# A change to a kernel

A Trainium2 kernel in Tile for eight cores. Each change is traced through the code before it is run; then its result is given, and at the end why.

## The reference

~~~python
import numpy as np
import jax
import jax.numpy as jnp
def _softmax(x, axis=-1):
    return jax.nn.softmax(x, axis=axis)
def _gelu(x):
    return jax.nn.gelu(x, approximate=True)
def _silu(x):
    return jax.nn.silu(x)
def _sigmoid(x):
    return jax.nn.sigmoid(x)
def _layernorm(x, axis=-1, eps=1e-5):
    m = jnp.mean(x, axis=axis, keepdims=True)
    v = jnp.var(x, axis=axis, keepdims=True)
    return (x - m) / jnp.sqrt(v + eps)
def _scatter_add(tgt, idx, src, axis=0):
    return tgt.at[idx].add(src)
def _segment_sum(src, seg, n):
    return jax.ops.segment_sum(src, seg, n)
kernel_name = 'mk_adj_preln_d2_adj_512_cae5a0'
def setup_float32(seed: int = 0):
    np.random.seed(seed)
    _w = jnp.asarray
    def _rec_inputs():
        import jax
        import jax.numpy as jnp
        _gk = jax.random.key(0)
        x = -0.0002928 + 1 * jax.random.normal(jax.random.fold_in(_gk, 1), (4096, 512), jnp.float32)
        _w = (1.0 + jnp.arange(4096, dtype=jnp.float32)) ** -0.5
        _w = _w / _w.mean()
        _pij = jnp.clip(0.000976562 * _w[:, None] * _w[None, :], 0.0, 1.0)
        _a = jax.random.uniform(jax.random.fold_in(_gk, 2), (4096, 4096)) < _pij
        _af = _a.astype(jnp.float32)
        adj = _af
        return x, adj
    x, adj = _rec_inputs()
    def _L0_gnn_setup():
        import jax, jax.numpy as jnp
        import numpy as np
        N = 8192
        D_IN = 512
        D_OUT = 512
        NEG_BIG = -9000000000000000.0
        key = jax.random.key(0)
        kx, ka, kw, kb, kn, ke = jax.random.split(key, 6)
        x = jax.random.normal(kx, (N, D_IN), dtype=jnp.float32)
        adj = (jax.random.uniform(ka, (N, N)) > 0.9).astype(jnp.float32)
        stdv = 1.0 / np.sqrt(D_OUT)
        weight = jax.random.uniform(kw, (D_IN, D_OUT), minval=-stdv, maxval=stdv, dtype=jnp.float32)
        bias = jax.random.uniform(kb, (D_OUT,), minval=-stdv, maxval=stdv, dtype=jnp.float32)
        node_w = jax.random.uniform(kn, (D_IN, 1), minval=-1.0, maxval=1.0, dtype=jnp.float32)
        stdv_e = 1.0 / np.sqrt(D_IN)
        edge_w = jax.random.uniform(ke, (D_IN, D_IN), minval=-stdv_e, maxval=stdv_e, dtype=jnp.float32)
        return {'x': x, 'adj': adj, 'weight': weight, 'bias': bias, 'node_w': node_w, 'edge_w': edge_w}
    _L0_gnn_all = _L0_gnn_setup()
    _L0_gnn_in = {k: v for k, v in _L0_gnn_all.items() if k in ('weight', 'bias', 'node_w', 'edge_w', )}
    del _L0_gnn_all
    def _L1_gnn_setup():
        import jax, jax.numpy as jnp
        import numpy as np
        N, IN_DIM, H, D = (4096, 512, 8, 64)
        NEG = -1000000000.0
        key = jax.random.key(0)
        k1, k2, k3, k4, k5, k6 = jax.random.split(key, 6)
        data = jax.random.normal(k1, (N, IN_DIM), dtype=jnp.float32)
        r = jax.random.uniform(k2, (N, N), dtype=jnp.float32)
        connectivity = jnp.where(r < 0.05, 0.0, NEG).astype(jnp.float32)
        lim_w = float(np.sqrt(6.0 / (IN_DIM + H * D)))
        W = jax.random.uniform(k3, (H * D, IN_DIM), jnp.float32, -lim_w, lim_w)
        b = jnp.zeros((H * D,), jnp.float32)
        lim_p = float(np.sqrt(6.0 / (H * D + 1)))
        src_proj = jax.random.uniform(k4, (1, H, D), jnp.float32, -lim_p, lim_p)
        trg_proj = jax.random.uniform(k5, (1, H, D), jnp.float32, -lim_p, lim_p)
        return {'data': data, 'connectivity': connectivity, 'W': W, 'b': b, 'src_proj': src_proj, 'trg_proj': trg_proj}
    _L1_gnn_all = _L1_gnn_setup()
    _L1_gnn_in = {k: v for k, v in _L1_gnn_all.items() if k in ('W', 'b', 'src_proj', 'trg_proj', )}
    del _L1_gnn_all
    return {
        "x": x,
        "adj": adj,
        "L0_gnn_weight": _L0_gnn_in["weight"],
        "L0_gnn_bias": _L0_gnn_in["bias"],
        "L0_gnn_node_w": _L0_gnn_in["node_w"],
        "L0_gnn_edge_w": _L0_gnn_in["edge_w"],
        "L1_gnn_W": _L1_gnn_in["W"],
        "L1_gnn_b": _L1_gnn_in["b"],
        "L1_gnn_src_proj": _L1_gnn_in["src_proj"],
        "L1_gnn_trg_proj": _L1_gnn_in["trg_proj"],
    }
def reference_float32(x, adj, L0_gnn_weight, L0_gnn_bias, L0_gnn_node_w, L0_gnn_edge_w, L1_gnn_W, L1_gnn_b, L1_gnn_src_proj, L1_gnn_trg_proj):
    import jax
    import jax.numpy as jnp
    def _L0_gnn_ref(x, adj, weight, bias, node_w, edge_w):
        import jax, jax.numpy as jnp
        import numpy as np
        N = 8192
        D_IN = 512
        D_OUT = 512
        NEG_BIG = -9000000000000000.0
        node_att = jax.nn.softmax(x @ node_w, axis=0)
        h = x @ edge_w
        e = h @ h.T
        e = jnp.where(adj > 0, e, NEG_BIG)
        edge_att = jax.nn.softmax(e, axis=1)
        combined_att = node_att * edge_att
        support = x @ weight
        output = adj * combined_att @ support
        return output + bias
    def _L1_gnn_ref(data, connectivity, W, b, src_proj, trg_proj):
        import jax, jax.numpy as jnp
        import numpy as np
        N, IN_DIM, H, D = (4096, 512, 8, 64)
        NEG = -1000000000.0
        data1 = (data @ W.T + b).reshape(N, H, D)
        src = jnp.einsum('nhd,xhd->nh', data1, src_proj)
        trg = jnp.einsum('nhd,xhd->nh', data1, trg_proj)
        e = src.T[:, :, None] + trg.T[:, None, :]
        e = jnp.where(e >= 0, e, 0.01 * e)
        e = e + connectivity[None, :, :]
        scores = jax.nn.softmax(e, axis=-1)
        out = jnp.einsum('hnm,hmd->hnd', scores, data1.transpose(1, 0, 2))
        out = out.transpose(1, 0, 2).reshape(N, H * D)
        return out
    h = jnp.maximum(_layernorm(x, axis=-1), 0.0)
    x = x + _L0_gnn_ref(h, adj, L0_gnn_weight, L0_gnn_bias, L0_gnn_node_w, L0_gnn_edge_w)
    h = jnp.maximum(_layernorm(x, axis=-1), 0.0)
    x = x + _L1_gnn_ref(h, adj, L1_gnn_W, L1_gnn_b, L1_gnn_src_proj, L1_gnn_trg_proj)
    return x
def setup_inputs():
    return {k: jnp.asarray(v).astype(jnp.bfloat16) for k, v in setup_float32(0).items()}
def reference(**inputs):
    out = reference_float32(**{k: v.astype(jnp.float32) for k, v in inputs.items()})
    return jax.tree.map(lambda v: v.astype(jnp.bfloat16), out)
~~~

## The kernel

This version passes the check below.

~~~python
from contextlib import ExitStack
import concourse.bass as bass
from concourse import mybir
from concourse.masks import make_identity
F32 = mybir.dt.float32
U32 = mybir.dt.uint32
BF = mybir.dt.bfloat16
ALU = mybir.AluOpType
ACTF = mybir.ActivationFunctionType
AX = mybir.AxisListType
ENG = mybir.EngineType
PSUM = bass.MemoryType.PSUM
GROUPS = [list(range(8))]
P = 128
N = 4096
D = 512
NB = 4
NEG_BIG = -9.0e15
H = 8
VW = 65
NH = 4
NA = 2
ONE = NA * VW
TOFF = H * VW + 2
VROW = TOFF + 2 * H
ACW = (NH + NA) * VW + 1
EARLY = 24
LATE = 6
LAST = 3
LIM = 20.0
def hcol(hd):
    return hd * VW + (hd >= NA)
def input_shard_spec():
    return {
        "x": (("core_a", "core_b", "hbm"), None),
        "adj": (("core_a", "core_b", "hbm"), None),
    }
def kernel(tc, ins, outs):
    nc = tc.nc
    with ExitStack() as top:
        top.enter_context(tc.manual_schedule(engines={ENG.PE, ENG.Activation, ENG.DVE, ENG.Pool, ENG.SP}))
        body(tc, nc, ins, outs[0], top)
def body(tc, nc, ins, out, top):
    V, A, G, T, S = nc.vector, nc.scalar, nc.gpsimd, nc.tensor, nc.sync
    x, adj = ins["x"], ins["adj"]
    et_dram = nc.dram_tensor("et_dram", [P, 32, NB * P], BF)
    keep = top.enter_context(tc.tile_pool(name="keep", bufs=1))
    ident = keep.tile([P, P], BF, name="ident")
    identf = keep.tile([P, P], F32, name="identf")
    onesf = keep.tile([P, P], F32, name="onesf")
    nhalf = keep.tile([P, NB], F32, name="nhalf")
    x1 = keep.tile([P, NB, D], F32, name="x1")
    wt = keep.tile([P, NB, D], BF, name="wt")
    wst = keep.tile([P, NB, 16], BF, name="wst")
    cst = keep.tile([P, 16], F32, name="cst")
    b1r = keep.tile([P, D], BF, name="b1r")
    natt = keep.tile([P, NB], F32, name="natt")
    lg_mine = keep.tile([P, NB], F32, name="lg_mine")
    gam = keep.tile([P, H, D], BF, name="gam")
    gcol = keep.tile([P, NB, H], F32, name="gcol")
    bet = [keep.tile([P, 8, H], F32, name=f"bet{c}") for c in range(NB)]
    vall = [keep.tile([P, 8, VROW], BF, name=f"vall{c}") for c in range(NB)]
    vm = [keep.tile([P, VROW], BF, name=f"vm{c}") for c in range(NB)]
    stm = keep.tile([P, NB], F32, name="stm")
    ets = [keep.tile([P, 8, NB * P], BF, name="ets0")]
    hT1_last = keep.tile([P, NB, P], BF, name="hT1_last")
    prj = {}
    sfx = [""]
    ok = keep.tile([1, 1], mybir.dt.int32, name="ok")
    def project_front(b, pool):
        st = pool.tile([P, 6], F32, tag="st1", name=f"st1{b}{sfx[0]}")
        V.bn_stats(st[:], x1[:, b, :])
        mv1 = pool.tile([P, 2], F32, tag="mv1", name=f"mv1{b}{sfx[0]}")
        V.bn_aggr(mv1[:], st[:])
        ve1 = pool.tile([P, 1], F32, tag="ve1", name=f"ve1{b}{sfx[0]}")
        V.tensor_scalar(ve1[:], mv1[:, 1:2], 1e-5, None, ALU.add)
        rs1 = pool.tile([P, 1], F32, tag="rs1", name=f"rs1{b}{sfx[0]}")
        G.tensor_tensor(rs1[:], ve1[:], nhalf[:, 0:1], ALU.pow)
        prj[b] = (mv1, rs1)
    def value_bias(b, op):
        G.tensor_tensor(x1[:, b, :], x1[:, b, :], b1r[:], op)
    def project_norm(b, pool):
        mv1, rs1 = prj[b]
        nm1 = pool.tile([P, 1], F32, tag="nm1", name=f"nm1{b}{sfx[0]}")
        V.tensor_scalar(nm1[:], mv1[:, 0:1], rs1[:, 0:1], -1.0, ALU.mult, ALU.mult)
        h1 = pool.tile([P, D], BF, tag="h1", name=f"h1{b}{sfx[0]}", bufs=1)
        A.activation(h1[:], x1[:, b, :], ACTF.Relu, bias=nm1[:, 0:1], scale=rs1[:, 0:1])
        prj[b] = h1
        if not sfx[0] and b < NB - 1:
            value_bias(b, ALU.add)
    def project_h1t(b, pool, ps):
        pt = ps.tile([P, NB, P], BF, tag="tr", name=f"pt1{b}{sfx[0]}")
        for k in range(NB):
            T.transpose(pt[:, k, :], prj[b][:, k * P:(k + 1) * P], ident[:])
        hT1 = pool.tile([P, NB, P], BF, tag="hT1", name=f"hT1{b}{sfx[0]}", bufs=1) if b < NB - 1 else hT1_last
        V.tensor_copy(hT1[:], pt[:])
        prj[b] = hT1
    def project_mm(b, pool, ps):
        hT1 = prj[b]
        pst = ps.tile([P, 16], F32, tag="tr", name=f"pst{b}{sfx[0]}")
        for k in range(NB):
            T.matmul(pst[:], hT1[:, k, :], wst[:, k, :], start=(k == 0), stop=(k == NB - 1))
        sts = pool.tile([P, 16], F32, tag="sts", name=f"sts{b}{sfx[0]}")
        V.tensor_tensor(sts[:], pst[:], cst[:], ALU.add)
        gb = pool.tile([P, H], BF, tag="gb", name=f"gb{b}{sfx[0]}")
        A.activation(gb[:], sts[:, 0:8], ACTF.Exp, scale=-0.99)
        dt_ = pool.tile([P, H], F32, tag="dt", name=f"dt{b}{sfx[0]}")
        A.activation(dt_[:], sts[:, 8:16], ACTF.Exp, scale=0.01)
        prj[b] = (hT1, sts, gb, dt_)
    def project_pd(b, ps):
        hT1, sts, gb, dt_ = prj[b]
        pd = ps.tile([P, D], F32, tag="acc", name=f"pd{b}{sfx[0]}")
        for k in range(NB):
            T.matmul(pd[:], hT1[:, k, :], wt[:, k, :], start=(k == 0), stop=(k == NB - 1))
        prj[b] = (pd, sts, gb, dt_)
    def project_gam(b, pool, ps):
        gb = prj[b][2]
        pg = ps.tile([P, H, P], BF, tag="tr", name=f"pg{b}")
        for hd in range(H):
            T.transpose(pg[:, hd, :], gb[:, hd:hd + 1].to_broadcast([P, P]), ident[:])
        V.tensor_copy(gam[:, :, b * P:(b + 1) * P], pg[:])
        V.tensor_copy(gcol[:, b, :], gb[:])
    def project_payload(b, pool, act=False):
        pd, sts, gb, dt_ = prj[b]
        pv = pd[:].rearrange("p (h w) -> p h w", w=64)
        for lo, hi in ((0, NA), (NA, H)):
            vv = vm[b][:, hcol(lo):hcol(lo) + (hi - lo) * VW].rearrange("p (h w) -> p h w", w=VW)
            if act:
                for hd in range(lo, hi):
                    A.activation(vv[:, hd - lo, 0:64], pv[:, hd], ACTF.Identity, scale=dt_[:, hd:hd + 1])
            else:
                V.tensor_tensor(vv[:, :, 0:64], pv[:, lo:hi], dt_[:, lo:hi].unsqueeze(2).to_broadcast([P, hi - lo, 64]), ALU.mult)
            V.tensor_copy(vv[:, :, 64], dt_[:, lo:hi])
        V.tensor_copy(vm[b][:, TOFF:VROW].bitcast(F32), sts[:, 8:16])
        V.tensor_reduce(stm[:, b:b + 1], sts[:], AX.X, ALU.max, apply_absolute_value=True)
    def beta(c):
        A.activation(bet[c][:], vall[c][:, :, TOFF:VROW].bitcast(F32), ACTF.Exp, scale=0.99)
    class Item:
        def __init__(self, g, n, lo, hi, pool):
            self.g, self.n, self.lo, self.hi, self.pool = g, n, lo, hi, pool
            self.c, self.r = n // 8, n % 8
            self.sl = slice(lo * P, hi * P)
            self.wd = (hi - lo) * P
        def place(self, k):
            self.w, self.p, self.e = wts[k % len(wts)], pts[k % len(pts)], ets[self.c]
        def hinge(self, k):
            self.place(k)
            bt = bet[self.c][:, self.r, :]
            for i in range(NH):
                hd = self.g * NH + i
                if i < NA:
                    A.activation(self.w[:, i, 0:self.wd], gam[:, hd, self.sl], ACTF.Relu, bias=bt[:, hd:hd + 1], scale=-1.0)
                else:
                    V.tensor_scalar(self.w[:, i, 0:self.wd], gam[:, hd, self.sl], bt[:, hd:hd + 1], None, ALU.max)
        def mul(self):
            def one(eng, a, b):
                eng.tensor_tensor(self.p[:, a:b, 0:self.wd], self.w[:, a:b, 0:self.wd], self.e[:, self.r, self.sl].unsqueeze(1).to_broadcast([P, b - a, self.wd]), ALU.mult)
            if self.pool == "all":
                one(G, 0, NH)
            elif self.pool == "one":
                one(G, 0, 1)
                one(V, 1, NH)
            elif self.pool == "half":
                one(G, 0, NA)
                one(V, NA, NH)
            else:
                one(V, 0, NH)
        def mm(self):
            c, r, g = self.c, self.r, self.g
            h0 = g * NH
            for ib in range(self.lo, self.hi):
                a = accs[g][ib]
                cw = NA * VW + (g == 0)
                T.matmul(a[:, NH * VW:NH * VW + cw], self.e[:, r, ib * P:(ib + 1) * P], vall[c][:, r, hcol(h0):hcol(h0) + cw], start=((g, ib) not in started), stop=False, skip_group_check=True)
                started.add((g, ib))
                for i in range(NH):
                    hd = h0 + i
                    T.matmul(a[:, i * VW:(i + 1) * VW], self.p[:, i, (ib - self.lo) * P:(ib - self.lo + 1) * P], vall[c][:, r, hcol(hd):hcol(hd) + VW], start=False, stop=False, skip_group_check=True)
    class Early(Item):
        def place(self, k):
            self.w = gT_all[1][:, 4 + k % 4, :].rearrange("p (h i) -> p h i", h=NH)
            self.p = room(k).rearrange("p (h i) -> p h i", h=NH)
            self.e = ets[0] if self.c == 0 else gT[:].rearrange("p f k i -> p (f k) i")
    started = set()
    early = {"n": 0, "prev": None, "mm": []}
    rooms = {}
    def room(k):
        if 6 <= k < 14:
            t = (k - 6) // 4
            if t not in rooms:
                rooms[t] = pb.tile([P, 2048], F32, tag="es", name=f"room{t}")
            q = (k - 6) % 4
            return rooms[t][:, q * 512:(q + 1) * 512].bitcast(BF)
        if 14 <= k < 18:
            if 2 not in rooms:
                rooms[2] = pat.tile([P, N], BF, tag="at", name="room2")
            return rooms[2][:, (k - 14) * 1024:(k - 13) * 1024]
        k -= 0 if k < 6 else 12
        return gT_all[k // 8][:, k % 8, :]
    def eitem(cnt=1, pool="half"):
        for _ in range(cnt):
            it = None
            k = early["n"]
            if k < EARLY:
                it = Early(k // 16, k % 16, 0, 2, pool)
                it.hinge(k)
                early["n"] += 1
            if early["prev"] is not None:
                early["prev"].mul()
                early["mm"].append(early["prev"])
            early["prev"] = it
    def emm(cnt):
        for it in early["mm"][:cnt]:
            it.mm()
        del early["mm"][:cnt]
    cc_ctx = ExitStack()
    late_ctx = ExitStack()
    with ExitStack() as ab:
        gat = ab.enter_context(tc.tile_pool(name="gat", bufs=1))
        pat = ab.enter_context(tc.tile_pool(name="pat", bufs=2))
        ps = ab.enter_context(tc.tile_pool(name="ps", bufs=2, space=PSUM))
        e_ctx = ExitStack()
        pse = e_ctx.enter_context(tc.tile_pool(name="pse", bufs=2, space=PSUM, side="right"))
        gT_all = [gat.tile([P, 8, NB * 256], BF, name=f"gT_all{i}") for i in range(2)]
        sup_all = [gat.tile([P, 8, 2 * D + 8 * (1 - i)], BF, name=f"sup_all{i}") for i in range(2)]
        gT = gat.tile([P, 2, NB, 256], BF, name="gT")
        bufs4 = [gT_all[0], gT_all[1], sup_all[0], sup_all[1]]
        ats = {}
        ctx_pa = ExitStack()
        ph = ctx_pa.enter_context(tc.tile_pool(name="ph", bufs=1))
        pa = ctx_pa.enter_context(tc.tile_pool(name="pa", bufs=1))
        hT = [ph.tile([P, NB, 256], BF, name=f"hT{i}") for i in range(2)]
        sup = [ph.tile([P, 2 * D + 8 * (1 - i)], BF, name=f"sup{i}") for i in range(2)]
        xin = pa.tile([P, NB, D], BF, name="xin")
        xv = x[:, :].rearrange("(b p) d -> p b d", p=P)
        S.dma_start(xin[:, 0:2, :], xv[:, 0:2, :])
        S.dma_start(xin[:, 2:4, :], xv[:, 2:4, :])
        warm = pa.tile([P, D], BF, name="warm")
        V.memset(warm[:], 0.0)
        V.memset(onesf[:], 1.0)
        for b in range(NB):
            V.memset(vm[b][:, ONE:ONE + 1], 1.0)
            V.memset(vm[b][:, TOFF - 1:TOFF], 0.0)
        V.memset(nhalf[:], -0.5)
        make_identity(nc, ident[:])
        make_identity(nc, identf[:])
        nw = pa.tile([P, NB], BF, name="nw")
        b0_bc = pa.tile([P, D], BF, name="b0_bc")
        b1c = pa.tile([P, NB], BF, name="b1c")
        spj = pa.tile([P, NB], BF, name="spj")
        tpj = pa.tile([P, NB], BF, name="tpj")
        w0 = pa.tile([P, NB, D], BF, name="w0")
        ew = pa.tile([P, NB, D], BF, name="ew")
        w1 = pa.tile([P, NB, D], BF, name="w1")
        def wload(t, name):
            S.dma_start(t[:], ins[name][:, :].rearrange("(c p) d -> p c d", p=P))
        ats[0] = pat.tile([P, N], BF, tag="at", name="at0")
        with nc.allow_non_contiguous_dma(reason="tiny column loads"):
            wload(w1, "L1_gnn_W")
            wload(ew, "L0_gnn_edge_w")
            S.dma_start(nw[:], ins["L0_gnn_node_w"][:, :].rearrange("(c p) o -> p (c o)", p=P))
            wload(w0, "L0_gnn_weight")
            S.dma_start(b1c[:], ins["L1_gnn_b"][:].rearrange("(c p) -> p c", p=P))
            S.dma_start(spj[:], ins["L1_gnn_src_proj"][:, :, :].rearrange("o h d -> (o h d)").rearrange("(c p) -> p c", p=P))
            S.dma_start(tpj[:], ins["L1_gnn_trg_proj"][:, :, :].rearrange("o h d -> (o h d)").rearrange("(c p) -> p c", p=P))
            S.dma_start(b0_bc[:], ins["L0_gnn_bias"][:].unsqueeze(0).to_broadcast([P, D]))
            S.dma_start(ats[0][:], adj[0:P, :])
        pw = pse.tile([P, 1024], F32, tag="e", name="pw")
        for _ in range(16):
            T.matmul(pw[:, 0:D], warm[:, 0:P], warm[:], start=True, stop=True)
        cc = cc_ctx.enter_context(tc.collective(replica_groups=GROUPS, shared_outs=[t[:].bitcast(U32) for t in bufs4 + vall], sems=8))
        def send(dst, src, i):
            cc.remote_dma_broadcast_einops(dst.bitcast(U32), src.bitcast(U32), remote_sem=cc.sems[i], repeat="R p f -> S p R f")
            cc.wait_inc(cc.sems[i], 16, acquire=[dst.bitcast(U32)])
        h = pa.tile([P, NB, D], BF, name="h")
        mv = pa.tile([P, NB, 2], F32, name="mv")
        ve = pa.tile([P, NB], F32, name="ve")
        rstd = pa.tile([P, NB], F32, name="rstd")
        nmr = pa.tile([P, NB], F32, name="nmr")
        halves = [slice(0, 2), slice(2, 4)]
        def stats(b):
            st = pa.tile([P, 6], F32, tag="st", bufs=4, name=f"st{b}")
            V.bn_stats(st[:], xin[:, b, :])
            V.bn_aggr(mv[:, b, :], st[:])
        def scale(hf):
            sl = halves[hf]
            V.tensor_scalar(ve[:, sl], mv[:, sl, 1], 1e-5, None, ALU.add)
            G.tensor_tensor(rstd[:, sl], ve[:, sl], nhalf[:, sl], ALU.pow)
        def norm(hf):
            sl = halves[hf]
            V.scalar_tensor_tensor(nmr[:, sl], mv[:, sl, 0], -1.0, rstd[:, sl], ALU.mult, ALU.mult)
            for b in range(2 * hf, 2 * hf + 2):
                A.activation(h[:, b, :], xin[:, b, :], ACTF.Relu, bias=nmr[:, b:b + 1], scale=rstd[:, b:b + 1])
        stats(0)
        stats(1)
        scale(0)
        stats(2)
        norm(0)
        stats(3)
        scale(1)
        def g_t(hf, e2):
            pm = ps.tile([P, 2, 256], F32, tag="acc", name=f"pg{hf}{e2}")
            for e in range(2):
                for k in range(NB):
                    T.matmul(pm[:, e, :], ew[:, k, (e2 * 2 + e) * P:(e2 * 2 + e + 1) * P], hT[hf][:, k, :], start=(k == 0 and e == 0), stop=(k == NB - 1), skip_group_check=True)
            (V.tensor_copy if e2 == 0 else A.copy)(gT[:, hf, e2 * 2:e2 * 2 + 2, :], pm[:])
            if e2:
                send(gT_all[hf][:], gT[:, hf].rearrange("p k i -> p (k i)"), hf)
        def h_t(b):
            pt = ps.tile([P, NB, P], BF, tag="tr", name=f"pth{b}")
            for k in range(NB):
                T.transpose(pt[:, k, :], h[:, b, k * P:(k + 1) * P], ident[:])
            V.tensor_copy(hT[b // 2][:, :, (b % 2) * P:(b % 2 + 1) * P], pt[:])
        ptw = pse.tile([P, NB, NB, P], BF, tag="e", name="ptw")
        def w_t(b):
            for k in range(NB):
                T.transpose(ptw[:, k, b, :], w1[:, b, k * P:(k + 1) * P], ident[:])
        h_t(0)
        w_t(0)
        w_t(1)
        norm(1)
        h_t(1)
        w_t(2)
        w_t(3)
        g_t(0, 0)
        h_t(2)
        h_t(3)
        g_t(0, 1)
        g_t(1, 0)
        g_t(1, 1)
        ats[1] = pat.tile([P, N], BF, tag="at", name="at1")
        V.tensor_copy(ats[1][0:1, 0:1], gT[0:1, 1, 3, 255:256])
        S.dma_start(ats[1][:], adj[P:2 * P, :])
        pbd = pa.tile([P, NB, 16], BF, name="pbd")
        V.memset(pbd[:], 0.0)
        for half in range(2):
            lo, hi = half * 64, half * 64 + 64
            for c in range(NB):
                V.tensor_copy(pbd[lo:hi, c, 2 * c + half:2 * c + half + 1], spj[lo:hi, c:c + 1])
                V.tensor_copy(pbd[lo:hi, c, 8 + 2 * c + half:9 + 2 * c + half], tpj[lo:hi, c:c + 1])
        for b in range(NB):
            G.tensor_tensor(x1[:, b, :], xin[:, b, :], b0_bc[:], ALU.add)
        def hTs(k, b):
            return hT[b // 2][:, k, (b % 2) * P:(b % 2 + 1) * P]
        pl = ps.tile([P, D], F32, tag="acc", name="pl")
        for b in range(NB):
            for k in range(NB):
                T.matmul(pl[:, b:b + 1], hTs(k, b), nw[:, k:k + 1], start=(b == 0 and k == 0), stop=(k == NB - 1), skip_group_check=True)
        V.tensor_copy(sup[0][:, 2 * D:2 * D + 8].bitcast(F32), pl[:, 0:NB])
        V.tensor_copy(lg_mine[:], pl[:, 0:NB])
        for b in range(NB):
            pm = ps.tile([P, D], F32, tag="acc", name=f"psup{b}")
            for k in range(NB):
                T.matmul(pm[:], hTs(k, b), w0[:, k, :], start=(k == 0), stop=(k == NB - 1))
            (V.tensor_copy if b % 2 else A.copy)(sup[b // 2][:, (b % 2) * D:(b % 2 + 1) * D], pm[:])
            if b % 2:
                send(sup_all[b // 2][:], sup[b // 2][:], 2 + b // 2)
        for k in range(NB):
            (V.tensor_copy if k % 2 else A.copy)(wt[:, k, :], ptw[:, k].rearrange("p b i -> p (b i)"))
        pm = ps.tile([P, D], F32, tag="acc", name="pwst")
        for k in range(NB):
            for c in range(NB):
                T.matmul(pm[:, k * 16:(k + 1) * 16], w1[:, c, k * P:(k + 1) * P], pbd[:, c, :], start=(k == 0 and c == 0), stop=(c == NB - 1), skip_group_check=True)
        V.tensor_copy(wst[:].rearrange("p k o -> p (k o)"), pm[:, 0:64])
        pm = ps.tile([P, D], F32, tag="acc", name="pcst")
        for c in range(NB):
            T.matmul(pm[:, 0:16], b1c[:, c:c + 1].to_broadcast([P, P]), pbd[:, c, :], start=(c == 0), stop=(c == NB - 1))
        V.tensor_copy(cst[:], pm[:, 0:16])
        ctx_pa.close()
        pq = ab.enter_context(tc.tile_pool(name="pq", bufs=2, reuse_waits="tile"))
        pq.tile([P, 32], BF, name="pqpad", bufs=1)
        pb = ab.enter_context(tc.tile_pool(name="pb", bufs=2, reuse_waits="tile"))
        es, mx, mad, pes, prs, rss, pts, acc = {}, {}, {}, {}, {}, {}, {}, {}
        def a_view(b):
            return ats[b][:].rearrange("p (r hf y) -> p hf r y", r=8, hf=2)
        def load_adj(b):
            ats[b] = pat.tile([P, N], BF, tag="at", name=f"at{b}")
            S.dma_start(ats[b][:], adj[b * P:(b + 1) * P, :])
            if b == 2:
                S.dma_start(b1r[:], ins["L1_gnn_b"][:].unsqueeze(0).to_broadcast([P, D]))
        def S_mad(b, u):
            hf, q = u // 2, u % 2
            mad[b, u] = pb.tile([P, 4, 256], BF, tag="mad", name=f"mad{b}{u}")
            V.tensor_scalar(mad[b, u][:], a_view(b)[:, hf, q * 4:(q + 1) * 4, :], 0.0, NEG_BIG, ALU.is_le, ALU.mult)
        def S_mm(b, u):
            hf, q = u // 2, u % 2
            pes[b, u] = pse.tile([P, 1024], F32, tag="e", name=f"pe{b}{u}")
            for r in range(2):
                r0 = q * 4 + r * 2
                for k in range(NB):
                    T.matmul(pes[b, u][:, r * D:(r + 1) * D], gT[:, b // 2, k, (b % 2) * P:(b % 2 + 1) * P], gT_all[hf][:, r0:r0 + 2, k * 256:(k + 1) * 256], start=(k == 0), stop=(k == NB - 1))
        def S_red(b, u):
            hf, q = u // 2, u % 2
            if u == 0:
                mx[b] = pb.tile([P, 4], F32, tag="mx", name=f"mx{b}")
            if q == 0:
                es[b, hf] = pb.tile([P, 2048], F32, tag="es", name=f"es{b}{hf}")
            V.tensor_tensor_reduce(es[b, hf][:, q * 1024:(q + 1) * 1024], pes[b, u][:], mad[b, u][:].rearrange("p r y -> p (r y)"), 1.0, -3.0e38, ALU.add, ALU.max, mx[b][:, u:u + 1])
        def scores(b, u):
            S_mad(b, u)
            S_mm(b, u)
            S_red(b, u)
        def X(b, q):
            pt = ps.tile([P, 8, P], BF, tag="tr", name=f"px{b}{q}")
            for j in range(8):
                T.transpose(pt[:, j, :], ats[b][:, j * D + q * P:j * D + (q + 1) * P], ident[:])
            et = pb.tile([P, 8, P], BF, tag="et", name=f"et{b}{q}")
            A.activation(et[:], pt[:], ACTF.Exp)
            S.dma_start(et_dram[:, q * 8:(q + 1) * 8, b * P:(b + 1) * P], et[:])
        def E(b, hf):
            if hf == 0:
                ngm = pb.tile([P, 1], F32, tag="ngm", name=f"ngm{b}")
                V.tensor_reduce(ngm[:], mx[b][:], AX.X, ALU.max, negate=True)
                rss[b] = (pb.tile([P, 2], F32, tag="rs", name=f"rs{b}"), ngm)
            rs, ngm = rss[b]
            prs[b, hf] = pb.tile([P, 8, 256], BF, tag="pr", bufs=3, name=f"pr{b}{hf}")
            A.activation(prs[b, hf][:].rearrange("p r y -> p (r y)"), es[b, hf][:], ACTF.Exp, bias=ngm[:, 0:1], accum_out=rs[:, hf:hf + 1])
        def M(b, hf):
            V.tensor_tensor(prs[b, hf][:], prs[b, hf][:], a_view(b)[:, hf], ALU.mult)
        def Tr(b, hf, g, eng):
            if g == 0:
                pts[b, hf] = pq.tile([P, 16, P], BF, tag="ptt", name=f"ptt{b}{hf}")
            pt = ps.tile([P, 8, P], BF, tag="tr", name=f"pt{b}{hf}{g}")
            for j in range(8):
                m = g * 8 + j
                T.transpose(pt[:, j, :], prs[b, hf][:, m // 2, (m % 2) * P:(m % 2 + 1) * P], ident[:])
            eng(pts[b, hf][:, g * 8:(g + 1) * 8, :], pt[:])
        def PV(b, hf, g):
            if hf == 0 and g == 0:
                acc[b] = ps.tile([P, D], F32, tag="acc", name=f"acc{b}")
            for m in range(g * 8, g * 8 + 8):
                T.matmul(acc[b][:], pts[b, hf][:, m, :], sup_all[hf][:, m // 2, (m % 2) * D:(m % 2 + 1) * D], start=(hf == 0 and m == 0), stop=(hf == 1 and m == 15))
        na = {}
        def node_att0():
            na["lg"] = pb.tile([P, 8, NB], F32, tag="lg", bufs=1, name="lg")
            V.tensor_copy(na["lg"][:], sup_all[0][:, :, 2 * D:2 * D + 8].bitcast(F32))
            na["lmx"] = pb.tile([P, 1], F32, tag="lmx", bufs=1, name="lmx")
            V.tensor_reduce(na["lmx"][:], na["lg"][:], AX.XY, ALU.max)
        def node_att1():
            p1 = ps.tile([1, P], F32, tag="tr", name="p1")
            T.transpose(p1[:], na["lmx"][:], identf[:])
            na["gm"] = pb.tile([1, 1], F32, tag="gm", bufs=1, name="gm")
            V.tensor_reduce(na["gm"][:], p1[:], AX.X, ALU.max, negate=True)
        def node_att2():
            p2 = ps.tile([P, 1], F32, tag="tr", name="p2")
            T.matmul(p2[:], na["gm"][:, 0:1].to_broadcast([1, P]), onesf[0:1, 0:1], start=True, stop=True)
            ngm = pb.tile([P, 1], F32, tag="ngmn", bufs=1)
            V.tensor_copy(ngm[:], p2[:])
            ex = pb.tile([P, 8 * NB], F32, tag="ex", bufs=1)
            na["sm"] = pb.tile([P, 1], F32, tag="sm", bufs=1, name="sm")
            A.activation(ex[:], na["lg"][:].rearrange("p r c -> p (r c)"), ACTF.Exp, bias=ngm[:, 0:1], accum_out=na["sm"][:])
            A.activation(natt[:], lg_mine[:], ACTF.Exp, bias=ngm[:, 0:1])
        def node_att3():
            p3 = ps.tile([P, 1], F32, tag="tr", name="p3")
            T.matmul(p3[:], onesf[:], na["sm"][:], start=True, stop=True)
            rt = pb.tile([P, 1], F32, tag="rt", bufs=1)
            V.reciprocal(rt[:], p3[:])
            V.tensor_scalar(natt[:], natt[:], rt[:, 0:1], None, ALU.mult)
        dens = {}
        def den_x1(b):
            rs, _ = rss[b]
            den = dens[b] = pb.tile([P, 1], F32, tag="den", name=f"den{b}")
            V.tensor_tensor(den[:], rs[:, 0:1], rs[:, 1:2], ALU.add)
            V.reciprocal(den[:], den[:])
            V.tensor_tensor(den[:], den[:], natt[:, b:b + 1], ALU.mult)
        def add_x1(b):
            V.scalar_tensor_tensor(x1[:, b, :], acc[b][:], dens[b][:, 0:1], x1[:, b, :], ALU.mult, ALU.add)
        dve, act = V.tensor_copy, A.copy
        scores(0, 0)
        scores(0, 1)
        X(0, 0)
        scores(0, 2)
        X(0, 1)
        scores(0, 3)
        E(0, 0)
        scores(1, 0)
        E(0, 1)
        S_mad(1, 1)
        S_mm(1, 1)
        M(0, 0)
        S_red(1, 1)
        S_mad(1, 2)
        S_mm(1, 2)
        Tr(0, 0, 0, dve)
        M(0, 1)
        S_red(1, 2)
        Tr(0, 0, 1, act)
        S_mad(1, 3)
        S_mm(1, 3)
        X(0, 2)
        node_att0()
        S_red(1, 3)
        for b in range(2):
            nx = b + 1
            first = b == 0
            PV(b, 0, 0)
            E(nx, 0)
            if first:
                node_att1()
            Tr(b, 1, 0, dve)
            if first:
                X(0, 3)
            PV(b, 0, 1)
            if first:
                node_att2()
            M(nx, 0)
            Tr(b, 1, 1, dve)
            if first:
                load_adj(2)
            PV(b, 1, 0)
            if first:
                node_att3()
            E(nx, 1)
            X(nx, 0)
            PV(b, 1, 1)
            X(nx, 1)
            M(nx, 1)
            den_x1(b)
            add_x1(b)
            project_front(b, pb)
            S_mad(b + 2, 0)
            S_mm(b + 2, 0)
            project_norm(b, pb)
            S_red(b + 2, 0)
            X(nx, 2)
            S_mad(b + 2, 1)
            S_mm(b + 2, 1)
            project_h1t(b, pb, ps)
            S_red(b + 2, 1)
            X(nx, 3)
            if b == 0:
                load_adj(3)
            S_mad(b + 2, 2)
            S_mm(b + 2, 2)
            project_mm(b, pb, ps)
            project_pd(b, ps)
            S_red(b + 2, 2)
            project_payload(b, pb)
            send(vall[b][:], vm[b][:], 4 + b)
            Tr(nx, 0, 0, dve)
            S_mad(b + 2, 3)
            S_mm(b + 2, 3)
            Tr(nx, 0, 1, act)
            project_gam(b, pb, ps)
            S_red(b + 2, 3)
        S.dma_start(ets[0][:, :, 0:256], et_dram[:, 0:8, 0:256])
        S.dma_start(gT[:].rearrange("p f k i -> p (f k) i"), et_dram[:, 8:16, 0:256])
        e_ctx.close()
        psA = late_ctx.enter_context(tc.tile_pool(name="psA", bufs=1, space=PSUM, reuse_waits="tile", side="right"))
        pairs = {}
        def open_pair(pool, g, lo):
            pairs[g, lo] = pool.tile([P, 2, 512], F32, name=f"acc{g}{lo}")
            accs[g] += [pairs[g, lo][:, 0, 0:ACW], pairs[g, lo][:, 1, 0:ACW]]
        accs = [[], []]
        for g in range(2):
            open_pair(psA, g, 0)
        beta(0)
        eitem()
        PV(2, 0, 0)
        E(3, 0)
        Tr(2, 1, 0, dve)
        eitem()
        PV(2, 0, 1)
        M(3, 0)
        Tr(2, 1, 1, dve)
        E(3, 1)
        eitem()
        X(3, 0)
        PV(2, 1, 0)
        eitem()
        M(3, 1)
        X(3, 1)
        eitem()
        den_x1(2)
        eitem()
        PV(2, 1, 1)
        Tr(3, 0, 0, dve)
        Tr(3, 0, 1, dve)
        eitem()
        add_x1(2)
        project_front(2, pb)
        beta(1)
        eitem()
        PV(3, 0, 0)
        X(3, 2)
        project_norm(2, pb)
        Tr(3, 1, 0, dve)
        eitem(2)
        PV(3, 0, 1)
        X(3, 3)
        S.dma_start(ets[0][:, :, 256:512], et_dram[:, 0:8, 256:512])
        Tr(3, 1, 1, dve)
        eitem(2)
        project_h1t(2, pb, ps)
        eitem()
        PV(3, 1, 0)
        project_mm(2, pb, ps)
        project_pd(2, ps)
        eitem(2)
        project_gam(2, pb, ps)
        PV(3, 1, 1)
        eitem()
        den_x1(3)
        eitem(1, None)
        project_payload(2, pb, True)
        send(vall[2][:], vm[2][:], 4 + 2)
        add_x1(3)
        project_front(3, pb)
        emm(9)
        eitem()
        project_norm(3, pb)
        eitem()
        value_bias(3, ALU.add)
        project_h1t(3, pb, ps)
        eitem()
        project_mm(3, pb, ps)
        emm(1)
        eitem()
        project_gam(3, pb, ps)
        project_pd(3, ps)
        eitem(EARLY + 1 - early["n"])
        project_payload(3, pb)
        send(vall[3][:], vm[3][:], 4 + 3)
        emm(EARLY)
    pc = late_ctx.enter_context(tc.tile_pool(name="pc", bufs=1, reuse_waits="tile"))
    oall = {(0, 0): pc.tile([P, 8, NB * NH * 64 + 2], BF, name="oall0")}
    for lo, hi in ((0, 2), (2, 3), (3, 4)):
        oall[1, lo] = pc.tile([P, 8, (hi - lo) * NH * 64], BF, name=f"oall1{lo}")
    wts = [pc.tile([P, NH, D], BF, name=f"w{i}") for i in range(6)]
    for c in (2, 3, 1):
        ets.append(pc.tile([P, 8, NB * P], BF, name=f"ets{c}"))
    ets.insert(1, ets.pop())
    pc.tile([P, 48], BF, name="pad")
    pts = [pc.tile([P, NH, D], BF, name=f"p{i}") for i in range(8)]
    for c in (1, 2, 3):
        S.dma_start(ets[c][:], et_dram[:, c * 8:(c + 1) * 8, :])
    ov = out[:, :].rearrange("(r b p) d -> p r b d", p=P, b=NB)
    om = {}
    def finish_rows(g, lo, hi):
        settle(g, lo, hi)
        om[g, lo] = pc.tile([P, (hi - lo) * NH * 64 + 2 * (g == 0)], BF, name=f"om{g}{lo}")
        if g == 0:
            range_flag(om[g, lo][:, NB * NH * 64:NB * NH * 64 + 2].bitcast(F32))
        parts = [(p, 2) for p in range(lo, hi, 2)] if hi - lo > 1 else [(lo, 1)]
        each = []
        for p0, nb in parts:
            o = p0 % 2
            a = pairs[g, p0 - o][:, o:o + nb, 0:(NH + NA) * VW].rearrange("p b (h w) -> p b h w", w=VW)
            each.append((p0, nb, a) + tuple(pc.tile([P, nb, n, w], F32, tag=t, bufs=2, name=f"{t}{g}{p0}") for t, n, w in (("sm", NA, VW), ("rd", NH, 1), ("q", NH, 64))))
        for p0, nb, a, sm, rd, q in each:
            V.tensor_tensor(sm[:], a[:, :, NH:NH + NA, :], gcol[:, p0:p0 + nb, g * NH:g * NH + NA].unsqueeze(3).to_broadcast([P, nb, NA, VW]), ALU.mult)
            V.reciprocal(rd[:, :, NA:NH, :], a[:, :, NA:NH, 64:65])
        for p0, nb, a, sm, rd, q in each:
            V.tensor_tensor(sm[:], a[:, :, 0:NA, :], sm[:], ALU.add)
            V.tensor_tensor(q[:, :, NA:NH, :], a[:, :, NA:NH, 0:64], rd[:, :, NA:NH, :].to_broadcast([P, nb, NH - NA, 64]), ALU.mult)
        for p0, nb, a, sm, rd, q in each:
            V.reciprocal(rd[:, :, 0:NA, :], sm[:, :, :, 64:65])
        for p0, nb, a, sm, rd, q in each:
            V.tensor_tensor(q[:, :, 0:NA, :], sm[:, :, :, 0:64], rd[:, :, 0:NA, :].to_broadcast([P, nb, NA, 64]), ALU.mult)
        for p0, nb, a, sm, rd, q in each:
            fin = om[g, lo][:, (p0 - lo) * NH * 64:(p0 - lo + nb) * NH * 64].rearrange("p (b f) -> p b f", b=nb)
            (G if g == 0 else V).tensor_tensor(fin, q[:].rearrange("p b h w -> p b (h w)"), x1[:, p0:p0 + nb, g * NH * 64:(g + 1) * NH * 64], ALU.add)
    def again(ctx):
        sfx[0] = "s"
        pf = ctx.enter_context(tc.tile_pool(name="pf", bufs=1))
        pw = ctx.enter_context(tc.tile_pool(name="pw", bufs=2))
        pz = ctx.enter_context(tc.tile_pool(name="pz", bufs=2, space=PSUM))
        RW = D + 2 * H
        raw = pf.tile([P, NB, RW], BF, name="raw")
        srow = pf.tile([P, NB, H], F32, name="srow")
        rall = pf.tile([P, 8, NB * RW], BF, name="rall")
        tb = pf.tile([P, N], F32, name="tb")
        om2 = pf.tile([P, NB * D], BF, name="om2")
        oall2 = pf.tile([P, 8, NB * D], BF, name="oall2")
        for b in range(NB):
            value_bias(b, ALU.subtract)
            project_front(b, pw)
            project_norm(b, pw)
            value_bias(b, ALU.add)
            project_h1t(b, pw, pz)
            project_mm(b, pw, pz)
            project_pd(b, pz)
            pd, sts, _, _ = prj[b]
            V.tensor_copy(raw[:, b, 0:D], pd[:])
            V.tensor_copy(raw[:, b, D:RW].bitcast(F32), sts[:, 8:16])
            V.tensor_copy(srow[:, b, :], sts[:, 0:8])
        def gather(dst, src):
            with tc.collective(replica_groups=GROUPS, shared_outs=[dst.bitcast(U32)], sems=1) as cs:
                cs.remote_dma_broadcast_einops(dst.bitcast(U32), src.bitcast(U32), remote_sem=cs.sems[0], repeat="R p f -> S p R f")
                cs.wait_inc(cs.sems[0], 16, acquire=[dst.bitcast(U32)])
        gather(rall[:], raw[:].rearrange("p b w -> p (b w)"))
        rv = rall[:].rearrange("p r (b w) -> p r b w", w=RW)
        for hd in range(H):
            for r in range(8):
                pt = pz.tile([P, NB * P], F32, tag="acc", name=f"ptb{hd}{r}")
                for c in range(NB):
                    T.transpose(pt[:, c * P:(c + 1) * P], rv[:, r, c, D + 2 * hd:D + 2 * hd + 2].bitcast(F32).to_broadcast([P, P]), identf[:])
                V.tensor_copy(tb[:, r * D:(r + 1) * D], pt[:])
            for b in range(NB):
                z = pw.tile([P, N], F32, tag="z", bufs=1, name=f"z{hd}{b}")
                V.tensor_scalar(z[:], tb[:], srow[:, b, hd:hd + 1], None, ALU.add)
                V.scalar_tensor_tensor(z[:], z[:], 0.01, z[:], ALU.mult, ALU.max)
                ad = pw.tile([P, N], BF, tag="ad", bufs=1, name=f"ad{hd}{b}")
                S.dma_start(ad[:], adj[b * P:(b + 1) * P, :])
                V.tensor_tensor(z[:], z[:], ad[:], ALU.add)
                nmx = pw.tile([P, 1], F32, tag="nmx", name=f"nmx{hd}{b}")
                V.tensor_reduce(nmx[:], z[:], AX.X, ALU.max, negate=True)
                pr = pw.tile([P, N], BF, tag="prs", bufs=1, name=f"prs{hd}{b}")
                den = pw.tile([P, 1], F32, tag="dens", name=f"dens{hd}{b}")
                A.activation(pr[:], z[:], ACTF.Exp, bias=nmx[:, 0:1], accum_out=den[:])
                V.reciprocal(den[:], den[:])
                po = pz.tile([P, 64], F32, tag="acc", name=f"po{hd}{b}")
                for r in range(8):
                    pt = pz.tile([P, NB, P], BF, tag="tr", name=f"pts{hd}{b}{r}")
                    for c in range(NB):
                        T.transpose(pt[:, c, :], pr[:, (r * NB + c) * P:(r * NB + c + 1) * P], ident[:])
                    pT = pw.tile([P, NB, P], BF, tag="pT", name=f"pT{hd}{b}{r}")
                    V.tensor_copy(pT[:], pt[:])
                    for c in range(NB):
                        T.matmul(po[:], pT[:, c, :], rv[:, r, c, hd * 64:(hd + 1) * 64], start=(r == 0 and c == 0), stop=(r == 7 and c == NB - 1))
                V.scalar_tensor_tensor(om2[:, b * D + hd * 64:b * D + (hd + 1) * 64], po[:], den[:, 0:1], x1[:, b, hd * 64:(hd + 1) * 64], ALU.mult, ALU.add)
        gather(oall2[:], om2[:])
        for r in range(8):
            S.dma_start(ov[:, r], oall2[:, r].rearrange("p (b d) -> p b d", d=D))
    queue = []
    late = {}
    state = {"k": 0, "prev": None}
    def step(item):
        k = state["k"]
        state["k"] += 1
        item.hinge(k)
        if state["prev"] is not None:
            state["prev"].mul()
        state["prev"] = item
        queue.append((k + (6 if item.pool == "all" else 3), k, item))
        drain(k)
    def drain(k):
        queue.sort(key=lambda q: q[:2])
        while queue and queue[0][0] <= k:
            queue.pop(0)[2].mm()
    def settle(g, lo, hi):
        rest = [q for q in queue if q[2].g == g and q[2].lo < hi and q[2].hi > lo]
        for q in rest:
            queue.remove(q)
            q[2].mm()
    def flush():
        if state["prev"] is not None:
            state["prev"].mul()
            state["prev"] = None
        drain(1 << 30)
    def range_flag(dst):
        fl = pc.tile([P, 3, NB], F32, name="fl")
        for ib in range(NB):
            V.tensor_copy(fl[:, 0, ib:ib + 1], accs[0][ib][:, ACW - 1:ACW])
        V.reciprocal(fl[:, 1, :], fl[:, 0, :])
        V.tensor_scalar(fl[:, 0:2, :], fl[:, 0:2, :], 4.0e-8, None, ALU.mult)
        V.tensor_copy(fl[:, 2, :], stm[:])
        V.tensor_reduce(dst, fl[:], AX.XY, ALU.max)
    def in_range():
        f1 = pc.tile([P, 1], F32, name="f1")
        V.tensor_reduce(f1[:], oall[0, 0][:, :, NB * NH * 64:NB * NH * 64 + 2].bitcast(F32), AX.XY, ALU.max)
        T.transpose(accs[0][0][0:1, 0:P], f1[:], identf[:])
    def in_range2():
        f2 = pc.tile([1, 1], F32, name="f2")
        V.tensor_reduce(f2[:], accs[0][0][0:1, 0:P], AX.X, ALU.max)
        V.tensor_scalar(ok[:], f2[:], LIM, None, ALU.is_le)
    tick = [0.5]
    def share(f):
        tick[0] += f
        if tick[0] >= 1:
            tick[0] -= 1
            return "all"
        return None
    cc_ctx.close()
    psB = late_ctx.enter_context(tc.tile_pool(name="psB", bufs=1, space=PSUM, reuse_waits="tile"))
    for g in range(2):
        open_pair(psB, g, 2)
    keys = list(oall)
    co_ctx = ExitStack()
    def ship(g, lo, hi):
        i = keys.index((g, lo))
        dst, src = oall[g, lo][:], om[g, lo][:]
        co.remote_dma_broadcast_einops(dst.bitcast(U32), src.bitcast(U32), remote_sem=co.sems[i], repeat="R p f -> S p R f")
        co.wait_inc(co.sems[i], 16, acquire=[dst.bitcast(U32)])
        gr = 4 // (hi - lo)
        for r in range(0, 8, gr):
            for b in range(lo, hi):
                f = NH * 64
                S.dma_start(ov[:, r:r + gr, b, g * f:(g + 1) * f], oall[g, lo][:, r:r + gr, (b - lo) * f:(b - lo + 1) * f])
    for n in range(16):
        step(Item(0, n, 2, 4, share(0.42)))
    beta(2)
    for n in range(16, 24):
        step(Item(0, n, 0, 4, share(0.335)))
    beta(3)
    co = co_ctx.enter_context(tc.collective(replica_groups=GROUPS, shared_outs=[oall[k][:].bitcast(U32) for k in keys], sems=len(keys)))
    for n in range(24, 32):
        step(Item(0, n, 0, 4, share(0.335)))
    for n in range(EARLY - 16):
        step(Item(1, n, 2, 4, share(0.42)))
    finish_rows(0, 0, 4)
    ship(0, 0, 4)
    for n in range(EARLY - 16, 32 - LATE):
        if n == 18:
            in_range()
        if n == 20:
            in_range2()
        if n == 22:
            okv = nc.values_load(ok[0:1, 0:1], min_val=0, max_val=1)
        step(Item(1, n, 0, 4, share(0.335)))
    for n in range(32 - LATE, 32):
        step(Item(1, n, 0, 2, share(0.42) if n < 28 else None))
    for n in range(32 - LATE, 32 - LAST):
        if n == 34 - LATE:
            finish_rows(1, 0, 2)
            ship(1, 0, 2)
        step(Item(1, n, 2, 4, "one" if n > 32 - LATE else None))
    for n in range(32 - LAST, 32):
        step(Item(1, n, 2, 3, "one"))
    for n in range(32 - LAST, 32):
        if n == 31:
            finish_rows(1, 2, 3)
            ship(1, 2, 3)
        step(Item(1, n, 3, 4, "one" if n < 31 else None))
    flush()
    finish_rows(1, 3, 4)
    ship(1, 3, 4)
    co_ctx.close()
    late_ctx.close()
    with tc.If(okv < 1):
        with ExitStack() as slow:
            again(slow)
~~~

## The check

Each version is built for the chip and then run in the instruction-level simulator with its race detector on. The run must end, and the outputs must be finite and agree with the reference within bounds. A version can fail by a data race, a semaphore race, a deadlock, NaN or inf, wrong values, a read of memory that it has not written, or a refusal by the build. The simulator fills memory that was never written with NaN and refuses most reads of bytes that still belong to an earlier tile. Tile gives a tile its slot at its first write; tiles of one tag take their slots in the order in which the code first writes them, while other ready work may be reordered; a deadlock over slots is found when the kernel is built.

## Change 1, to the kernel above

~~~diff
--- before.py
+++ after.py
@@ -26,7 +26,7 @@
 ACW = (NH + NA) * VW + 1
 EARLY = 24
 LATE = 6
-LAST = 3
+LAST = 4
 LIM = 20.0
 def hcol(hd):
     return hd * VW + (hd >= NA)
@@ -811,11 +811,11 @@
     for n in range(32 - LATE, 32):
         step(Item(1, n, 0, 2, share(0.42) if n < 28 else None))
     for n in range(32 - LATE, 32 - LAST):
+        step(Item(1, n, 2, 4, "one" if n > 32 - LATE else None))
+    for n in range(32 - LAST, 32):
         if n == 34 - LATE:
             finish_rows(1, 0, 2)
             ship(1, 0, 2)
-        step(Item(1, n, 2, 4, "one" if n > 32 - LATE else None))
-    for n in range(32 - LAST, 32):
         step(Item(1, n, 2, 3, "one"))
     for n in range(32 - LAST, 32):
         if n == 31:
~~~

### Trace

1. Hunks in order. Hunk 1: `LAST` goes from 3 to 4. It is used in only three places, the ranges of the last three loops. Hunk 2: the block `if n == 34 - LATE: finish_rows(1, 0, 2); ship(1, 0, 2)` moves from the loop over `Item(1, n, 2, 4)` to the loop over `Item(1, n, 2, 3)`. Touched: `wts` (6 tiles), `pts` (8 tiles), `pairs[1, 0]` and `pairs[1, 2]` in PSUM, `queue`, the tags sm/rd/q, and `co.sems`.

2. Loop ranges with LATE = 6, LAST = 4. The (0,2) loop runs n = 26..31, the (2,4) loop n = 26, 27, the (2,3) loop n = 28..31, the (3,4) loop n = 28..31. Row 2 gets 26, 27 and 28..31. Row 3 gets 26, 27 and 28..31. Each (row, n) is covered once, so no product is lost or doubled.

3. Does the moved block still run exactly once? `34 - LATE` is 28. The (2,4) loop now stops at 27, and the (2,3) loop starts at 28, so the test is true on its first trip. The call falls after the step of `Item(1, 27, 2, 4)` and before the item for n = 28, the same place as before. It runs once, and the `ship` order stays (0,0), (1,0), (1,2), (1,3).

4. Counts of k. Group 0 takes 16 + 8 + 8 = 32 steps, then 8 for (1, 0..7, 2, 4) gives k = 32..39, n = 8..25 gives 40..57, and the (0,2) items give 58..63. The (2,4) items are 64, 65; the (2,3) items are 66..69; the (3,4) items are 70..73. One step more than before.

5. Could `settle(1, 0, 2)` issue a `mm` whose `mul` is not yet issued? At that point `state["prev"]` is item 65 with lo = 2, and `q[2].lo < hi` is 2 < 2, false, so it stays queued. The last (0,2) item, k = 63, is due at 66 and is still in the queue. Its `mul` was issued in step 64 by `state["prev"].mul()`. Items 58 and 59, if "all", are due at 64 and 65 and are drained. Nothing is read ahead of its write.

6. Same question for `finish_rows(1, 2, 3)` at n = 31, before step k = 73. Item 72 is `prev`, with lo = 3, and 3 < 3 is false. Row 2's last item is k = 69, due at 72, drained in step 72; its `mul` was issued in step 70. Items 64 and 65, which also cover row 2, were drained at 67 and 68. So all row 2 matmuls precede the reads in the code, and the reads of `pairs[1, 2][:, 0]` get a tracked dependence on them.

7. Bank use after that read. `open_pair` makes `[P, 2, 512]` F32, 2048 bytes per half, so rows 2 and 3 lie in separate banks. The remaining matmuls, items 70..73, write `accs[1][3]`, the second half, while VectorE reads the first. The Trainium skill's page on PSUM says accesses to different banks run clean. Nothing left in the queue touches row 2's bank.

8. Buffer reuse in the longer tail. `w` of item 66 is 66 % 6 = 0 and is rewritten by item 72; `mul` of 66 was issued in step 67. `p` of 65 is 65 % 8 = 1 and is rewritten by the `mul` of item 73, issued in `flush`; the `mm` of 65 was issued at 68. Due offsets are at most 6, under the 8 tiles. No wait points forward: the `mul` on VectorE or GpSimd waits for the writes of `w` in its item's `hinge`, issued before it, and for matmuls already issued, and those for earlier `mul`s. A cycle between the engines has no link to start from.

9. End of the run. Item 73 has n = 31, so its pool is None. `flush` issues its `mul`, then `drain(1 << 30)` issues 71..73, item 70 having gone at 73. `finish_rows(1, 3, 4)` follows with row 3 complete. Each `first` start on these banks happened at early n, recorded in `started`, so the added item uses start=False.

10. Operands and space. `Item(1, 28, 2, 3, "one")` has wd = 128 and slices like those of n = 29. GpSimd touches only SBUF `p`, `w` and `e`. No tile is added; names `om10`, `om12`, `om13` and the tags sm/rd/q come in the same order and shapes. The space is unchanged.

11. Weighing. The riskiest access is VectorE's read of row 2 in `finish_rows(1, 2, 3)` while row 3 matmuls run. It is closed by `settle`'s overlap test together with the split of rows over `pairs[g, p0 - o][:, o:o + nb]`. The change only splits the item for n = 28 in two. The forecast is a pass.

Verdict before the run: it passes the check (chance of passing: 96 in 100).

### Result

The version passed the check.

## Why change 1 passed

A near version gave wrong values:

~~~text
AssertionError: relative error 4.992475e-01 > 2e-2
assert 0.49924750000350065 < 0.02
~~~

From that version to this one:

~~~diff
--- before.py
+++ after.py
@@ -812,9 +812,9 @@
         step(Item(1, n, 0, 2, share(0.42) if n < 28 else None))
     for n in range(32 - LATE, 32 - LAST):
+        step(Item(1, n, 2, 4, "one" if n > 32 - LATE else None))
+    for n in range(32 - LAST, 32):
         if n == 34 - LATE:
             finish_rows(1, 0, 2)
             ship(1, 0, 2)
-        step(Item(1, n, 2, 4, "one" if n > 32 - LATE else None))
-    for n in range(32 - LAST, 32):
         step(Item(1, n, 2, 3, "one"))
     for n in range(32 - LAST, 32):
~~~

The easiest place to break is the test `if n == 34 - LATE:`, which is 28. With `LAST = 4` the loop `range(32 - LATE, 32 - LAST)` runs 26 and 27 only. The near version keeps the block there, so by the code `finish_rows(1, 0, 2)` and `ship(1, 0, 2)` never run, and the build has nothing to refuse.

Those calls are the normal path's only store of heads 4 to 7 for row blocks 0 and 1 on every core: two of four blocks times half the columns, a quarter of the output. The message's 0.499 is close to the square root of one quarter, likely a norm ratio with that quarter missing. The metric is not printed. The message is finite although unwritten memory is said to be NaN, so what those output bytes held is not shown.

This version puts the test in `range(32 - LAST, 32)`, which starts at 28. It fires once, before the first `Item(1, n, 2, 3, "one")`. `settle` then issues the one matmul set still queued for rows 0 and 1, k = 63, before VectorE reads those banks. The rule comes from the code: a block guarded by equality must sit in a loop whose range holds that value.

The trace in hindsight. The forecast was right. Step 3 decided it: it computes `34 - LATE` as 28, sees that the (2,4) loop stops at 27, and finds the test true on the first trip of the next loop. The near run confirms that this placement is what matters. The recount gives k = 58..63, 64 and 65, 66..69 and 70..73, ten steps in the last three loops against nine before. The pass settles for the simulator the doubts about `settle` with `prev` pending, reuse of `wts` and `pts`, and the row 2 read beside row 3 matmuls. A chip was not run.

To carry over. When a constant that bounds adjacent loops changes, list each loop's trips and check that every block guarded by `n == ...` inside them still fires exactly once, after its data is issued.
